# Reschedule of the context load, high/low split and their engine steps ahead of the V projections in a cross-attention block

A Trainium2 kernel in raw Bass, reviewed for correctness before it was run.

## The reference

~~~python
import numpy as np
import jax
import jax.numpy as jnp
def _softmax(x, axis=-1):
    return jax.nn.softmax(x, axis=axis)
def _gelu(x):
    return jax.nn.gelu(x, approximate=True)
def _silu(x):
    return jax.nn.silu(x)
def _sigmoid(x):
    return jax.nn.sigmoid(x)
def _layernorm(x, axis=-1, eps=1e-05):
    m = jnp.mean(x, axis=axis, keepdims=True)
    v = jnp.var(x, axis=axis, keepdims=True)
    return (x - m) / jnp.sqrt(v + eps)
def _scatter_add(tgt, idx, src, axis=0):
    return tgt.at[idx].add(src)
def _segment_sum(src, seg, n):
    return jax.ops.segment_sum(src, seg, n)
kernel_name = 'mk_xattn_seq_d1_seqx_r4_95ed9b'
def setup_inputs(seed: int=0):
    np.random.seed(seed)
    _w = jnp.asarray
    def _rec_inputs():
        import jax
        import jax.numpy as jnp
        _rk = jax.random.key(seed)
        x = 7.22e-05 + 1 * jax.random.normal(jax.random.fold_in(_rk, 1), (4, 512, 512), jnp.float32)
        _lenS = 512 - jax.random.randint(jax.random.fold_in(_rk, 7), (4,), 0, max(1, 512 // 4) + 1, jnp.int32)
        _lenS2 = 512 - jax.random.randint(jax.random.fold_in(_rk, 8), (4,), 0, max(1, 512 // 4) + 1, jnp.int32)
        _ctx_2048P = jax.random.normal(jax.random.fold_in(_rk, 11), (4, 16, 512), jnp.float32)
        _ctx_2048c = jax.random.dirichlet(jax.random.fold_in(_rk, 511), 0.3 * jnp.ones((16,), jnp.float32), (4, 512))
        _ctx_2048t = jnp.einsum('bsk,bkd->bsd', _ctx_2048c, _ctx_2048P)
        _ctx_2048t = _ctx_2048t * jax.lax.rsqrt(jnp.mean(jnp.square(_ctx_2048t)) + 1e-12) * 0.953939
        ctx_2048 = 2.81802e-05 + 1.00001 * (_ctx_2048t + 0.3 * jax.random.normal(jax.random.fold_in(_rk, 611), (4, 512, 512), jnp.float32))
        _validS = jnp.arange(512)[None, :] < _lenS[:, None]
        _validS2 = jnp.arange(512)[None, :] < _lenS2[:, None]
        _causal = jnp.tril(jnp.ones((512, 512), dtype=bool))
        mask_BxS2_bf1 = jnp.ones((4, 512), dtype=bool)
        return (x, ctx_2048, mask_BxS2_bf1)
    x, ctx_2048, mask_BxS2_bf1 = _rec_inputs()
    def _L0_xattn_setup():
        import jax, jax.numpy as jnp
        import numpy as np
        D = 512
        H = 16
        HD = D // H
        INNER = 4 * D
        EPS = 1e-05
        def layer_norm(x, w, b):
            mu = jnp.mean(x, axis=-1, keepdims=True)
            var = jnp.mean(jnp.square(x - mu), axis=-1, keepdims=True)
            return (x - mu) * jax.lax.rsqrt(var + EPS) * w + b
        key = jax.random.key(seed)
        ks = jax.random.split(key, 12)
        B, LQ, LK = (4, 256, 512)
        std = 0.02
        inp = {'hidden_states': jax.random.normal(ks[0], (B, LQ, D), jnp.float32), 'encoder_hidden_states': jax.random.normal(ks[1], (B, LK, D), jnp.float32), 'encoder_attention_mask': jnp.ones((B, LK), dtype=bool), 'ln1_w': jnp.ones((D,), jnp.float32), 'ln1_b': jnp.zeros((D,), jnp.float32), 'q_w': jax.random.normal(ks[2], (D, D), jnp.float32) * std, 'q_b': jnp.zeros((D,), jnp.float32), 'k_w': jax.random.normal(ks[3], (D, D), jnp.float32) * std, 'k_b': jnp.zeros((D,), jnp.float32), 'v_w': jax.random.normal(ks[4], (D, D), jnp.float32) * std, 'v_b': jnp.zeros((D,), jnp.float32), 'cproj_w': jax.random.normal(ks[5], (D, D), jnp.float32) * std, 'cproj_b': jnp.zeros((D,), jnp.float32), 'ln2_w': jnp.ones((D,), jnp.float32), 'ln2_b': jnp.zeros((D,), jnp.float32), 'fc_w': jax.random.normal(ks[6], (D, INNER), jnp.float32) * std, 'fc_b': jnp.zeros((INNER,), jnp.float32), 'proj_w': jax.random.normal(ks[7], (INNER, D), jnp.float32) * std, 'proj_b': jnp.zeros((D,), jnp.float32)}
        return inp
    _L0_xattn_all = _L0_xattn_setup()
    _L0_xattn_in = {k: v for k, v in _L0_xattn_all.items() if k in ('ln1_w', 'ln1_b', 'q_w', 'q_b', 'k_w', 'k_b', 'v_w', 'v_b', 'cproj_w', 'cproj_b', 'ln2_w', 'ln2_b', 'fc_w', 'fc_b', 'proj_w', 'proj_b')}
    del _L0_xattn_all
    return {'x': x, 'ctx_2048': ctx_2048, 'mask_BxS2_bf1': mask_BxS2_bf1, 'L0_xattn_ln1_w': _L0_xattn_in['ln1_w'], 'L0_xattn_ln1_b': _L0_xattn_in['ln1_b'], 'L0_xattn_q_w': _L0_xattn_in['q_w'], 'L0_xattn_q_b': _L0_xattn_in['q_b'], 'L0_xattn_k_w': _L0_xattn_in['k_w'], 'L0_xattn_k_b': _L0_xattn_in['k_b'], 'L0_xattn_v_w': _L0_xattn_in['v_w'], 'L0_xattn_v_b': _L0_xattn_in['v_b'], 'L0_xattn_cproj_w': _L0_xattn_in['cproj_w'], 'L0_xattn_cproj_b': _L0_xattn_in['cproj_b'], 'L0_xattn_ln2_w': _L0_xattn_in['ln2_w'], 'L0_xattn_ln2_b': _L0_xattn_in['ln2_b'], 'L0_xattn_fc_w': _L0_xattn_in['fc_w'], 'L0_xattn_fc_b': _L0_xattn_in['fc_b'], 'L0_xattn_proj_w': _L0_xattn_in['proj_w'], 'L0_xattn_proj_b': _L0_xattn_in['proj_b']}
def reference(x, ctx_2048, mask_BxS2_bf1, L0_xattn_ln1_w, L0_xattn_ln1_b, L0_xattn_q_w, L0_xattn_q_b, L0_xattn_k_w, L0_xattn_k_b, L0_xattn_v_w, L0_xattn_v_b, L0_xattn_cproj_w, L0_xattn_cproj_b, L0_xattn_ln2_w, L0_xattn_ln2_b, L0_xattn_fc_w, L0_xattn_fc_b, L0_xattn_proj_w, L0_xattn_proj_b):
    import jax
    import jax.numpy as jnp
    def _L0_xattn_ref(hidden_states, encoder_hidden_states, encoder_attention_mask, ln1_w, ln1_b, q_w, q_b, k_w, k_b, v_w, v_b, cproj_w, cproj_b, ln2_w, ln2_b, fc_w, fc_b, proj_w, proj_b):
        import jax, jax.numpy as jnp
        import numpy as np
        D = 512
        H = 16
        HD = D // H
        INNER = 4 * D
        EPS = 1e-05
        def layer_norm(x, w, b):
            mu = jnp.mean(x, axis=-1, keepdims=True)
            var = jnp.mean(jnp.square(x - mu), axis=-1, keepdims=True)
            return (x - mu) * jax.lax.rsqrt(var + EPS) * w + b
        B, LQ, _ = hidden_states.shape
        LK = encoder_hidden_states.shape[1]
        residual = hidden_states
        x = layer_norm(hidden_states, ln1_w, ln1_b)
        q = (x @ q_w + q_b).reshape(B, LQ, H, HD).transpose(0, 2, 1, 3)
        k = (encoder_hidden_states @ k_w + k_b).reshape(B, LK, H, HD).transpose(0, 2, 1, 3)
        v = (encoder_hidden_states @ v_w + v_b).reshape(B, LK, H, HD).transpose(0, 2, 1, 3)
        scale = 1.0 / np.sqrt(HD).astype(np.float32)
        scores = jnp.einsum('bhqd,bhkd->bhqk', q, k) * scale
        mask = encoder_attention_mask[:, None, None, :]
        mask_value = jnp.finfo(scores.dtype).min
        scores = jnp.where(mask, scores, mask_value)
        attn = jax.nn.softmax(scores, axis=-1)
        out = jnp.einsum('bhqk,bhkd->bhqd', attn, v)
        out = out.transpose(0, 2, 1, 3).reshape(B, LQ, D)
        out = out @ cproj_w + cproj_b
        hidden = out + residual
        residual = hidden
        y = layer_norm(hidden, ln2_w, ln2_b)
        y = jax.nn.gelu(y @ fc_w + fc_b, approximate=True)
        y = y @ proj_w + proj_b
        return residual + y
    x = _L0_xattn_ref(x, ctx_2048, mask_BxS2_bf1, L0_xattn_ln1_w, L0_xattn_ln1_b, L0_xattn_q_w, L0_xattn_q_b, L0_xattn_k_w, L0_xattn_k_b, L0_xattn_v_w, L0_xattn_v_b, L0_xattn_cproj_w, L0_xattn_cproj_b, L0_xattn_ln2_w, L0_xattn_ln2_b, L0_xattn_fc_w, L0_xattn_fc_b, L0_xattn_proj_w, L0_xattn_proj_b)
    return x
_drawn_inputs = setup_inputs
def setup_inputs(seed=0):
    import zlib
    import numpy as np
    out = dict(_drawn_inputs(seed))
    spreads = {'L0_xattn_ln1_w': (1.0, 0.6),
     'L0_xattn_ln1_b': (0.0, 0.8),
     'L0_xattn_q_b': (0.0, 0.8),
     'L0_xattn_k_b': (0.0, 0.8),
     'L0_xattn_v_b': (0.0, 0.1),
     'L0_xattn_cproj_b': (0.0, 0.1),
     'L0_xattn_ln2_w': (1.0, 0.2),
     'L0_xattn_ln2_b': (0.0, 0.342),
     'L0_xattn_fc_b': (0.0, 0.1),
     'L0_xattn_proj_b': (0.0, 0.1)}
    factors = {'L0_xattn_q_w': 7.391, 'L0_xattn_k_w': 7.323}
    for name, (base, spread) in spreads.items():
        noise = np.random.default_rng([zlib.crc32(name.encode()), seed]).standard_normal(out[name].shape)
        drawn = base * np.exp(spread * noise) if base else spread * noise
        out[name] = jnp.asarray(drawn.astype(out[name].dtype))
    for name, factor in factors.items():
        out[name] = (out[name] * factor).astype(out[name].dtype)
    return out
~~~

## The kernel before

This version deadlocked:

~~~text
DeadlockException: Deadlock detected!
simulate(): machine quiescent with 53 timeline(s) still parked — deadlock:
  core 0 I-1401: parked on DeviceAcquire { device: Engine { engine: PE, component: WAIT_STAGE }, role: OTHER, parts: DeviceParts { mask: 65535, mode: 0 } }
  core 0 I-1401: parked on SemWait { wait: SyncWait { sync_type: semaphore, id: 146, ant_name: Some("s_g_cv"), wait_mode: sem_ge_imm, wait_value: Some(3), wait_reg: None }, receive_overhead_ns: 29 }
  core 0 I-1402: parked on DeviceAcquire { device: Engine { engine: PE, component: WAIT_STAGE }, role: OTHER, parts: DeviceParts { mask: 65535, mode: 0 } }
  core 0 I-1403: parked on DeviceAcquire { device: Engine { engine: PE, component: WAIT_STAGE }, role: OTHER, parts: DeviceParts { mask: 65535, mode: 0 } }
  core 0 I-1405: parked on DeviceAcquire { device: Engine { engine: PE, component: WAIT_STAGE }, role: OTHER, parts: DeviceParts { mask: 65535, mode: 0 } }
  core 0 I-1407: parked on DeviceAcquire { device: Engine { engine: PE, component: WAIT_STAGE }, role: OTHER, parts: DeviceParts { mask: 65535, mode: 0 } }
  core 0 I-1409: parked on DeviceAcquire { device: Engine { engine: PE, component: WAIT_STAGE }, role: OTHER, parts: DeviceParts { mask: 65535, mode: 0 } }
  core 0 I-1410: parked on DeviceAcquire { device: Engine { engine: PE, component: WAIT_STAGE }, role: OTHER, parts: DeviceParts { mask: 65535, mode: 0 } }
[cut]
~~~

Parts that the change does not touch are left out, as marked.

~~~python
import concourse.bass as bass
from concourse import mybir
from contextlib import ExitStack
def cross_attention_block(nc: bass.Bass, x, ctxT, mask, vecs, q_w, k_w, v_w, c_w, c_b, fc_w, pj_w, pj_b, out):
    F32 = mybir.dt.float32
    R = mybir.dt.float32r
    U8 = mybir.dt.uint8
    ALU = mybir.AluOpType
    ACT = mybir.ActivationFunctionType
    AX = mybir.AxisListType
    B = 4
    SCALE = 1.0 / float(32 ** 0.5)
    EPS = 1e-5
    NS = 16
    NF = 16
    NI = 4 * NS
    NJ = B * NF
    ctx = ExitStack()
    with ctx:
        def sb(name, shape, dt):
            return ctx.enter_context(nc.sbuf_tensor(name, shape, dt))
        with nc.sbuf_tensor("SUMS", [128, 4, 512], F32) as SUMS:
            pass
        BIG = sb("BIG", [128, 24576], R)
        with nc.sbuf_tensor("WK", [128, 8192], R) as WK:
            pass
        with nc.sbuf_tensor("Pt", [128, 6, 2, 512], F32) as Pt, nc.sbuf_tensor("HN", [128, 4, 512], F32) as HN:
            pass
        SLX = sb("SLX", [128, 8192], R)
        with nc.sbuf_tensor("RAWY", [128, 2, 4, 512], F32) as RAWY:
            pass
        YT0 = sb("YT0", [128, 2, 4, 512], R)
        with nc.sbuf_tensor("V", [128, 2, 4, 512], F32) as V:
            with nc.sbuf_tensor("CF", [128, 2, 4, 512], F32) as CF:
                pass
            with nc.sbuf_tensor("CV", [128, 2, 4, 512], R) as CV:
                pass
        RW = sb("RW", [128, 2, 1024], F32)
        YT1 = sb("YT1", [128, 2, 4, 512], R)
        HR = sb("HR", [128, 2, 2, 512], R)
# ... lines 41 to 43 left out
        FU = sb("FU", [128, 2, 512], F32)
# ... lines 45 to 60 left out
        WV = [part(BIG, i * 2048, 4) for i in range(2)]
        WKQ = [part(WK, i * 2048, 4) for i in range(4)]
        CT = [[part(BIG, 4096 + (2 * i + s) * 2048, 4) for s in range(2)] for i in range(2)]
        XT = [[part(BIG, 12288 + (2 * i + s) * 2048, 4) for s in range(2)] for i in range(2)]
        QK = [BIG[:, 20480 + i * 1024:20480 + (i + 1) * 1024].rearrange("p (s n) -> p s n", s=2) for i in range(4)]
        WC = [part(BIG, 20480 + i * 2048, 4) for i in range(2)]
        STK = [[part(BIG, 4096 * i + s * 2048, 4) for s in range(2)] for i in (1, 3, 2)]
        AT = [part(BIG, 16384 + s * 2048, 4) for s in range(2)]
        YT = [YT0, YT1]
        LN = [HN, R0, R0, R0]
# ... lines 71 to 76 left out
        PLACE = [(BIG, 1), (BIG, 6), (BIG, 7), (BIG, 4), (BIG, 5), (BIG, 2), (SLX, 0), (SLX, 1), (BIG, 0), (BIG, 3),
# ... lines 78 to 81 left out
        ps = [ctx.enter_context(nc.psum_tensor(f"ps{i}", [128, 2, 512], F32)) for i in range(4)]
        def bank(i):
            return ps[i // 2][:, i % 2, :]
        qs = nc.dram_tensor("qs", (NS, 2, 4, 32, 512), F32, kind="Internal").ap()
        ks = nc.dram_tensor("ks", (NS, 2, 4, 32, 512), F32, kind="Internal").ap()
        hd = nc.dram_tensor("hd", (16, 128, 512), F32, kind="Internal").ap()
        mk = nc.dram_tensor("mk", (B, 512), F32, kind="Internal").ap()
        on = nc.dram_tensor("on", (1, 512), F32, kind="Internal").ap()
# ... lines 90 to 95 left out
        RAW_X = [(3, 0), (2, 1), (0, 2), (2, 2)]
        RAW_C = [(1, 0), (1, 1), (3, 1), (1, 2)]
        S = {}
        for name in ("cst",
# ... lines 100 to 105 left out
            S[name] = ctx.enter_context(nc.semaphore("s_" + name))
        for name, n in (("d_st", 3), ("d_qk", 4), ("d_xr", 4), ("d_hd", 4), ("d_h", 4), ("d_hb", 4), ("d_o", 4), ("d_cv", 4), ("d_w", 2), ("d_hi", 2), ("d_mb", 4)):
            for i in range(n):
                S[f"{name}{i}"] = ctx.enter_context(nc.semaphore(f"s_{name}{i}"))
        for i, parts in enumerate((4, 4, 2, 2)):
            for h in range(parts):
                S[f"d_raw{i}{h}"] = ctx.enter_context(nc.semaphore(f"s_d_raw{i}{h}"))
# ... lines 113 to 126 left out
        PARTS = {}
# ... lines 128 to 141 left out
        ENDS = {i: u for i in PARTS for part in PARTS[i] for u, k in part if k == 3}
        UNITS = [ENDS[i] for i in range(NI) if i in ENDS]
        YT_STEPS = (50, 52, 54, 56)
        def ready(u):
            return "p_un", UNITS.index(u) + 1
        def left(u):
            kind, b, c = u
            return ("a_v" if kind == "v" else "v_cp", 4 * b + c + 1)
        EARLY = 6
        GROUPS = {i: EARLY + i for i in range(NI) if EARLY + i < 4 * NS}
        TURNS = {4 * q + 4 - EARLY: q for q in range(1, NS)}
        def plan_psum():
# ... lines 154 to 176 left out
            for i in range(NI):
# ... lines 178 to 184 left out
                if i in YT_STEPS:
                    ring_b(("yt", YT_STEPS.index(i)))
                if i in GROUPS:
                    group(GROUPS[i])
# ... lines 189 to 192 left out
        PSUM, RA, RB = plan_psum()
        NA, NB = len(RA), len(RB)
# ... lines 195 to 207 left out
        SLABS = (50, 56, 57, 60, 61)
        block = ctx.enter_context(nc.Block())
        @block.sync
        def _(eng):
# ... lines 212 to 243 left out
            def load_lead(s):
                n = s % 2
                if s < 2:
                    sp.wait_ge("p_tr", 12)
                elif s < 14:
                    sp.wait_ge("p_rb", RB[("s1", 16 * (s - 2) + 15)] + 1)
                else:
                    sp.wait_ge(*ready(("v", 3, 3)))
                sp.wait_ge(f"d_qk{s % 4}", 32 * (2 * (s // 4) + 2))
                for h, scr in ((0, qs), (1, ks)):
                    eng.dma_start(lead(s)[:, h, :].bitcast(F32), scr[s, 0].rearrange("j d t -> (j d) t")).then_inc(S[f"d_hi{n}"], 16)
            def load_mask(b):
                if b >= 2:
                    sp.wait_ge("v_rb", RB[("s1", 64 * (b - 1) - 1)] + 1)
                sp.wait_ge("d_mk", 16)
                eng.dma_start(FU[:, b % 2, :], mk[b].partition_broadcast(128)).then_inc(S[f"d_mb{b}"], 16)
            def store_max(q):
                sp.wait_ge("a_ra", RA[("mt", q)] + 1)
                eng.dma_start(STK[q % 3][0].bitcast(F32)[97:98, :, :], mT[:, :].bitcast(F32)).then_inc(S["d_m"], 16)
            def load_context(b):
                if b > 1:
                    sp.wait_ge(*ready(("v", b - 1, 3)))
                for k in range(4):
                    eng.dma_start(CF[:, 1, k, :], cv[b][:, k, :]).then_inc(S[f"d_cv{k}"], 16)
            def load_slab(f):
                n = f % 2
                if f < 2:
                    sp.wait_ge("p_pv", 48)
                else:
                    sp.wait_ge(*lows(f - 2))
                eng.dma_start(RW[:, n, 0:512].rearrange("p (k n) -> p k n", k=4),
                              kp(fc_w)[:, :, f * 128:(f + 1) * 128]).then_inc(S[f"d_w{n}"], 16)
                eng.dma_start(RW[:, n, 512:1024], pj_w[f * 128:(f + 1) * 128, :]).then_inc(S[f"d_w{n}"], 16)
            def ln2_load(b):
                if b == 0:
                    sp.wait_ge(*made(3, 11))
                elif b == 1:
                    sp.wait_ge("p_sm", 1)
                else:
                    sp.wait_ge("p_ym", 4 * (b - 1))
                for c in range(4):
                    sp.wait_ge(f"d_hd{c}", 16 * (b + 1))
                    eng.dma_start(LN[b][:, c, :], hd[4 * b + c]).then_inc(S[f"d_h{c}"], 16)
            for h in range(4):
                eng.dma_start(raw[0][:, h:h + 1, :], kp(v_w)[:, h:h + 1, :]).then_inc(S[f"d_raw0{h}"], 16)
                eng.dma_start(raw[1][:, h:h + 1, :], cv[0][:, h:h + 1, :]).then_inc(S[f"d_raw1{h}"], 16)
            load_raw(2, kp(k_w), 2)
            load_raw(3, xv[0], 2)
            sp.wait_ge("v_lo", 7)
            load_raw(0, kp(q_w), 2)
            sp.wait_ge("v_lo", 8)
            load_raw(1, cv[1], 2)
            eng.dma_start(R2[0:4, 0, 0:128].bitcast(U8), mask).then_inc(S["d_m8"], 16)
            sp.wait_ge("v_mf", 2)
            eng.dma_start(mk, R2[0:4, 1, :]).then_inc(S["d_mk"], 16)
            sp.wait_ge("cst", 3)
            eng.dma_start(on.rearrange("a (p c) -> (a p) c", c=32), ones[0:16, :]).then_inc(S["d_on"], 16)
            eng.dma_start(cbt[:, :], c_b.partition_broadcast(128)).then_inc(S["d_cb"], 16)
            sp.wait_ge("v_lo", 9)
            sp.wait_ge("g_lo", 1)
            load_raw(2, xv[1], 2)
            for b in range(B):
                for g in range(4):
                    store_qk(b, g, 0)
                if b == 2:
                    load_stack(0)
                if b == 0:
                    sp.wait_ge("p_tr", 4)
                    load_raw(3, cv[2], 2)
                if b == 1:
                    sp.wait_ge("g_lo", 5)
                    load_raw(1, cv[3], 2)
                    sp.wait_ge("p_tr", 8)
                    load_raw(2, xv[3], 2)
                if b == 3:
                    store_max(0)
                    load_stack(1)
                for g in range(4):
                    store_qk(b, g, 1)
                    if b == 0 and g == 1:
                        sp.wait_ge("g_lo", 3)
                        load_raw(0, xv[2], 2)
                if b == 1:
                    load_mask(0)
                    load_lead(0)
                    load_lead(1)
            load_lead(2)
            load_stack(2)
            sp.wait_ge("g_xl", 16)
            eng.dma_start(R2[:, :, :], kp(c_w)).then_inc(S["d_wc"], 16)
            for i in range(NI):
                s, kc = divmod(i, 4)
                b = i // 16
                if kc == 0 and s >= 1 and s + 2 < NS:
                    load_stack(s + 2)
                if i in TURNS:
                    store_max(TURNS[i])
                if i % 16 == 0 and b < 3:
                    load_context(b + 1)
                if i in (1, 12, 28):
                    load_mask(1 + (1, 12, 28).index(i))
                if kc == 3 and s + 3 < NS:
                    load_lead(s + 3)
                if i - 1 in ENDS and ENDS[i - 1][0] == "c":
                    u = ENDS[i - 1]
                    sp.wait_ge(*left(u))
                    eng.dma_start(hd[4 * u[1] + u[2]], R2[:, u[2], :]).then_inc(S[f"d_hd{u[2]}"], 16)
                if i % 16 == 11:
                    for c in range(4):
                        if b == 0:
                            sp.wait_ge("v_wc", c + 1)
                        else:
                            sp.wait_ge(f"d_hd{c}", 16 * b)
                        eng.dma_start(R2[:, c, :], xv[b][:, c, :]).then_inc(S[f"d_xr{c}"], 16)
                if i == 28:
                    ln2_load(0)
                if i == 48:
                    load_slab(0)
                    load_slab(1)
                if i in SLABS:
                    load_slab(SLABS.index(i) + 2)
            sp.wait_ge("g_xc", 16)
            eng.dma_start(cbt[:, :], pj_b.partition_broadcast(128)).then_inc(S["d_pb"], 16)
            for i in range(NJ + 1):
                b, f = divmod(i, NF)
                if i >= 1 and f == 0:
                    for c in range(4):
                        sp.wait_ge("v_o", 4 * (b - 1) + c + 1)
                        eng.dma_start(ov[4 * (b - 1) + c], R2[:, c, :]).then_inc(S[f"d_o{c}"], 16)
                if 4 <= i < 8:
                    c = i - 4
                    sp.wait_ge("v_cp", 12 + c + 1)
                    eng.dma_start(hd[12 + c], R2[:, c, :]).then_inc(S[f"d_hd{c}"], 16)
                if 1 <= i < 9:
                    load_slab(i + 6)
                if i == 9:
                    load_slab(15)
                if i < NJ:
                    if f == (8 if b == 0 else 3):
                        for c in range(4):
                            if b == 0:
                                sp.wait_ge(f"d_hd{c}", 64)
                            else:
                                sp.wait_ge(f"d_o{c}", 16 * b)
                            eng.dma_start(R2[:, c, :], hd[4 * b + c]).then_inc(S[f"d_hb{c}"], 16)
                    if b + 1 < B and f == 2:
                        ln2_load(b + 1)
            for c in range(4):
                sp.wait_ge(f"d_o{c}", 64)
        @block.tensor
        def _(eng):
            pe = Lane(eng)
            def mm3(outp, a, b, first, last):
                eng.matmul(outp, a[0], b[0], start=first, stop=False)
                eng.matmul(outp, a[1], b[0], start=False, stop=False)
                return eng.matmul(outp, a[0], b[1], start=False, stop=last)
            def psum(key):
                bk, before = PSUM[key]
                if before:
                    pe.wait_ge(*before)
                return bank(bk)
            def first_V():
                for h in range(4):
                    pe.wait_ge("v_hi", h + 1)
                    pe.wait_ge("a_hi", h + 1)
                    pe.wait_ge("v_lo", 2 * h + 2)
                    for c in range(4):
                        ins = mm3(psum((0, c)), [a[:, h, c * 128:(c + 1) * 128] for a in CT[0]],
                                  [w[:, h, :] for w in WV], h == 0, h == 3)
                        if h == 3:
                            ins.then_inc(S["p_pj"], 1)
            def product(u, k):
                kind, b, c = u
                outp = psum(u) if k == 0 else bank(PSUM[u][0])
                cols_c = slice(c * 128, (c + 1) * 128)
                if kind == "v":
                    pe.wait_ge("g_cv", 4 * b + k - 3)
                    ins = mm3(outp, [CV[:, h, k, cols_c] for h in range(2)], [w[:, k, :] for w in WV], k == 0, k == 3)
                else:
                    pe.wait_ge("v_wc", k + 1)
                    pe.wait_ge("a_ah", 4 * b + k + 1)
                    pe.wait_ge("g_al", 4 * b + k + 1)
                    ins = mm3(outp, [a[:, k, cols_c] for a in AT], [w[:, k, :] for w in WC], k == 0, k == 3)
                if k == 3:
                    ins.then_inc(S["p_un"], 1)
# ... lines 429 to 477 left out
            def s2(i, j):
                s, kc = divmod(i, 4)
                Q_, K_ = STK[s % 3]
# ... lines 481 to 523 left out
            def fc(i):
                b, f = divmod(i, NF)
                sl = slab(f)
                Y = YT[b % 2]
# ... lines 528 to 571 left out
            for i in range(NI):
# ... lines 573 to 580 left out
                if i in YT_STEPS:
                    k = YT_STEPS.index(i)
                    pe.wait_ge("v_nm", 20)
                    y_turn(0, k, psum(("yt", k))).then_inc(S["p_rb"], 1)
# ... lines 585 to 623 left out
        def _(eng):
# ... lines 625 to 657 left out
                if i < 3:
                    act.wait_ge(*made(3, 11))
                else:
                    act.wait_ge("p_pv", i - 2)
                    act.wait_ge(*added((i - 3) // 4, (i - 3) % 4 // 2, j // 2))
                eng.activation(Pt[:, r, j % 2, :], bank(PSUM[("s2", i, j)][0]), ACT.Exp, scale=SCALE).then_inc(S["a_ra"], 1)
            def split_out(s):
                b, g = divmod(s, 4)
                ta = R1[:, 3, :]
                act.wait_ge("g_at", s + 1)
                eng.activation(ta, ta, ACT.Identity, bias=vec[:, 4, g:g + 1]).then_inc(S["a_ab"], 1)
                act.wait_ge("a_ab", s + 1)
                if g == 0:
                    act.wait_ge(*(ready(("c", b - 1, 3)) if b else made(3, 11)))
                eng.activation(AT[0][:, g, :], ta, ACT.Copy).then_inc(S["a_ah"], 1)
            def copy_pv(s):
                act.wait_ge("p_pv", 4 * s + 4)
                if s:
                    act.wait_ge("g_at", s)
                else:
                    act.wait_ge("g_lo", 7)
                eng.activation(R1[:, 0, :], bank(6), ACT.Copy).then_inc(S["a_pv"], 1)
            def copy_v(u):
                kind, b, c = u
                act.wait_ge(*ready(u))
                if b >= 2:
                    act.wait_ge("p_pv", 16 * (b - 1))
                eng.activation(V[:, b % 2, c, :], bank(PSUM[u][0]), ACT.Copy).then_inc(S["a_v"], 1)
            def context_high(b, k):
                act.wait_ge(f"d_cv{k}", 16 * b)
                eng.activation(CV[:, 0, k, :], CF[:, 1, k, :], ACT.Copy).then_inc(S["a_cv"], 1)
            def gelu(i):
                b, f = divmod(i, NF)
                n = i % 2
                g = HN[:, n, :] if i < 12 else R1[:, n, :]
                act.wait_ge("p_fc", i + 1)
                if i < 2:
                    act.wait_ge("p_rb", RB[("yt", 3)] + 1)
                elif i in (12, 13):
                    act.wait_ge("g_at", NS)
                else:
                    act.wait_ge("v_hl", i - 1)
                eng.activation(g, bank(4 + i % 2), ACT.Gelu_apprx_tanh, bias=fcb[:, f:f + 1]).then_inc(S["a_g"], 1)
            eng.dma_start(cols[:, :], vecs).then_inc(S["d_vec"], 16)
            for h in range(4):
                act.wait_ge(f"d_raw1{h}", 16)
                eng.activation(CT[0][0][:, h:h + 1, :], raw[1][:, h:h + 1, :], ACT.Copy).then_inc(S["a_hi"], 1)
            for h in range(2):
                act.wait_ge(f"d_raw2{h}", 16)
                eng.activation(WKQ[0][:, 2 * h:2 * h + 2, :], raw[2][:, 2 * h:2 * h + 2, :], ACT.Copy).then_inc(S["a_hi"], 1)
            act.wait_ge("d_raw01", 32)
            eng.activation(WKQ[2][:, 2:4, :], raw[0][:, 2:4, :], ACT.Copy).then_inc(S["a_hi"], 1)
            for b in range(B):
                for c in range(4 if b == 0 else 0):
                    act.wait_ge(*made(0, c))
                    eng.activation(V[:, 0, c, :], bank(PSUM[(0, c)][0]), ACT.Copy).then_inc(S["a_v"], 1)
                for g in range(4):
                    if b == 0 and g == 2:
                        x_high(0)
                    qk_high(b, g, 0)
                if b < 3:
                    split_ctx(b + 1)
                    if b:
                        x_high(b + 1)
                for g in range(4):
                    if b == 3 and g == 2:
                        copy_maxima(0)
                    qk_high(b, g, 1)
                if b == 0:
                    x_high(1)
            for i in range(NI):
                s, kc = divmod(i, 4)
                b = i // 16
                exp(i, 0)
                exp(i, 1)
                if i in TURNS:
                    copy_maxima(TURNS[i])
                if kc == 1 and s:
                    copy_pv(s - 1)
                exp(i, 2)
                exp(i, 3)
                if i in ENDS and ENDS[i][0] == "v":
                    copy_v(ENDS[i])
                if i >= 5 and kc == 3 and (s - 1) % 4:
                    split_out(s - 1)
                if i >= 5 and kc == 2 and (s - 2) % 4 == 0:
                    split_out(s - 2)
                if b < 3 and i % 16 in (3, 4, 6, 7):
                    context_high(b + 1, (3, 4, 6, 7).index(i % 16))
                if i in YT_STEPS:
                    k = YT_STEPS.index(i)
                    act.wait_ge("v_rb", RB[("yt", k)] + 1)
                    eng.activation(YT0[:, 0, k, :], turned(k), ACT.Copy).then_inc(S["a_xh"], 1)
                if 1 <= i <= 4:
                    act.wait_ge("d_wc", 16)
                    for n in range(4):
                        act.wait_ge(f"d_qk{n}", 256)
                    eng.activation(WC[0][:, i - 1, :], R2[:, i - 1, :], ACT.Copy).then_inc(S["a_wc"], 1)
            copy_pv(NS - 1)
            for i in range(NJ):
                b, f = divmod(i, NF)
                gelu(i)
                if i == 0:
                    split_out(NS - 1)
                if b + 1 < B and 11 <= f < 15:
                    k = f - 11
                    act.wait_ge("v_fu", 16 + 4 * b + k + 1)
                    if k == 0 and b:
                        act.wait_ge("p_fc", 16 * b)
                    elif k == 0:
                        act.wait_ge("p_pv", NI)
                    eng.activation(YT[(b + 1) % 2][:, 0, k, :], FU[:, k % 2, :], ACT.Copy).then_inc(S["a_xh"], 1)
        @block.vector
        def _(eng):
            dve = Lane(eng)
            def statistics(src, slot, n, c):
                eng.bn_stats(st[:, c, :], src[:, c, :]).then_inc(S["v_bn"], 1)
            def variances(slot, n):
                dve.wait_ge("v_bn", 4 * n + 4)
                for c in range(4):
                    eng.bn_aggr(mv[:, slot, c, :], st[:, c, :]).then_inc(S["v_ag"], 1)
                dve.wait_ge("v_ag", 4 * n + 4)
                eng.tensor_scalar(ve[:, slot, :], mv[:, slot, :, 1], EPS, None, ALU.add).then_inc(S["v_ve"], 1)
            def norm(src, slot, n, c):
                dve.wait_ge("g_rs", n + 1)
                eng.tensor_scalar(src[:, c, :], src[:, c, :], mv[:, slot, c, 0:1], rs[:, slot, c:c + 1],
                                  ALU.subtract, ALU.mult).then_inc(S["v_nm"], 1)
            def x_norm(b):
                i, n = RAW_X[b]
                for c in range(4):
                    dve.wait_ge(f"d_raw{i}{c // 2}", 16 * (n + 1))
                    statistics(raw[i], b % 2, b, c)
                variances(b % 2, b)
                for c in range(4):
                    norm(raw[i], b % 2, b, c)
            def x_affine(b):
                dve.wait_ge("d_vec", 16)
                if b == 0:
                    dve.wait_ge("d_mk", 16)
                if b >= 2:
                    dve.wait_ge(*made(b - 2, 11))
                for k in range(4):
                    dve.wait_ge("p_tr", 4 * b + k + 1)
                    if b:
                        dve.wait_ge("g_xl", 4 * (b - 1) + k + 1)
                    eng.tensor_scalar(R2[:, k, :], bank(k), vec[:, 0, k:k + 1], vec[:, 1, k:k + 1],
                                      ALU.mult, ALU.add).then_inc(S["v_fu"], 1)
            def qk_low(b, g, which):
                kq = 8 * b + 4 * which + g
                u = (b, 4 + 4 * which + g)
                dve.wait_ge("d_vec", 16)
                dve.wait_ge("a_qh", kq + 1)
                eng.scalar_tensor_tensor(
                    out=QK[kq % 4][:, 1, :], in0=bank(PSUM[u][0]), scalar=vec[:, 3 - which, g:g + 1],
                    in1=QK[kq % 4][:, 0, :].bitcast(F32), op0=ALU.add, op1=ALU.subtract).then_inc(S["v_ql"], 1)
            def maximum(tile):
                s, n = divmod(tile, 16)
                qc, j = divmod(n, 4)
                dve.wait_ge("p_rb", RB[("s1", tile)] + 1)
                if s >= 2:
                    dve.wait_ge("p_ra", RA[("mt", s - 2)] + 1)
                dve.wait_ge(f"d_mb{s // 4}", 16)
                scores = bank(PSUM[("s1", tile)][0])
                eng.tensor_tensor_reduce(out=scores, in0=scores, in1=FU[:, s // 4 % 2, :], scale=1.0, scalar=-3.4e38, op0=ALU.add,
                                         op1=ALU.max, accum_out=mx[:, s % 2, 4 * j + qc:4 * j + qc + 1]).then_inc(S["v_rb"], 1)
            def residual(u):
                kind, b, c = u
                dve.wait_ge(*ready(u))
                dve.wait_ge("g_xc", 4 * b + c + 1)
                eng.tensor_tensor(R2[:, c, :], bank(PSUM[u][0]), R2[:, c, :], ALU.add).then_inc(S["v_cp"], 1)
            def divide_a(s):
                dve.wait_ge(*summed(s))
                eng.transpose(R1[:, 1, :], bank(PSUM[("sm", s)][0])).then_inc(S["v_rb" if s < NS - 1 else "v_t1"], 1)
            def divide_b(s):
                dve.wait_ge(*(("v_rb", RB[("sm", s)] + 1) if s < NS - 1 else ("v_t1", 1)))
                eng.reciprocal(rc[:, :], R1[:, 1, 0:512:32]).then_inc(S["v_rc"], 1)
# ... lines 834 to 911 left out
            for i in range(NI):
# ... lines 913 to 916 left out
                if i in YT_STEPS:
                    k = YT_STEPS.index(i)
                    dve.wait_ge("p_rb", RB[("yt", k)] + 1)
                    if k >= 2:
# ... lines 921 to 945 left out
                if i in SLABS:
                    split_slab(SLABS.index(i))
            split_slab(5)
            for i in range(NJ + 1):
# ... lines 950 to 988 left out
                        dve.wait_ge("p_ym", 4 * b + k + 1)
                        dve.wait_ge("g_xl", 16 + 4 * b + k + 3)
                        eng.tensor_scalar(FU[:, k % 2, :], bank(6 + f % 2), vec[:, 5, k:k + 1], vec[:, 6, k:k + 1],
                                          ALU.mult, ALU.add).then_inc(S["v_fu"], 1)
        @block.gpsimd
        def _(eng):
            pool = Lane(eng)
            def low(dst, src, high, name):
                eng.tensor_tensor(dst, src, high.bitcast(F32), ALU.subtract).then_inc(S[name], 1)
            def root(slot, n):
                pool.wait_ge("cst", 4)
                pool.wait_ge("v_ve", n + 1)
                eng.tensor_tensor(rs[:, slot, :], ve[:, slot, :], mh[:, :], ALU.pow).then_inc(S["g_rs"], 1)
            def x_low(b):
                for k in range(4):
                    pool.wait_ge("a_xh", 4 * b + k + 1)
                    low(XT[b % 2][1][:, k, :], R2[:, k, :], XT[b % 2][0][:, k, :], "g_xl")
            def ctx_low(b):
                i = RAW_C[b][0]
                for h in range(2):
                    pool.wait_ge("a_hi", 6 + 2 * b + h)
                    low(CT[b % 2][1][:, 2 * h:2 * h + 2, :], raw[i][:, 2 * h:2 * h + 2, :],
                        CT[b % 2][0][:, 2 * h:2 * h + 2, :], "g_lo")
            def context_low(b, k):
                pool.wait_ge("a_cv", 4 * b + k - 3)
                low(CV[:, 1, k, :], CF[:, 1, k, :], CV[:, 0, k, :], "g_cv")
            def out_low(s):
                pool.wait_ge("a_ah", s + 1)
                low(AT[1][:, s % 4, :], R1[:, 3, :], AT[0][:, s % 4, :], "g_al")
            def divide_c(s):
                pool.wait_ge("v_t2", s + 1)
                pool.wait_ge("a_pv", s + 1)
                if s:
                    pool.wait_ge("a_ah", s)
                eng.tensor_tensor(R1[:, 3, :], R1[:, 0, :], R1[:, 2, :], ALU.mult).then_inc(S["g_at"], 1)
            def y_low(b, k):
                pool.wait_ge("a_xh", 16 + 4 * b + k + 1)
                if b == 0:
                    pool.wait_ge(*summed(11))
                low(YT[b % 2][:, 1, k, :], FU[:, k % 2, :] if b else turned(k), YT[b % 2][:, 0, k, :], "g_xl")
            def slab_low(f):
                sl = slab(f)
                for h in range(2):
                    pool.wait_ge("v_sh", 2 * f + h + 1)
                    low(sl[2 * h + 1], RW[:, f % 2, 512 * h:512 * h + 512], sl[2 * h], "g_sl")
            eng.memset(ident[:, :], 0.0).then_inc(S["cst"], 1)
            pool.wait_ge("cst", 1)
            eng.affine_select(out=ident[:, :], in_=ident[:, :], compare_op=ALU.not_equal, fill=1.0, base=0,
                              pattern=[[-1, 128]], channel_multiplier=1).then_inc(S["cst"], 1)
            eng.memset(ones[:, :], 1.0).then_inc(S["cst"], 1)
            eng.memset(mh[:, :], -0.5).then_inc(S["cst"], 1)
            pool.wait_ge("a_hi", 5)
            low(WKQ[1][:, 0:2, :], raw[2][:, 0:2, :], WKQ[0][:, 0:2, :], "g_lo")
            root(0, 0)
            pool.wait_ge("v_hi", 5)
            low(WKQ[3][:, 0:2, :], raw[0][:, 0:2, :], WKQ[2][:, 0:2, :], "g_lo")
            pool.wait_ge("a_hi", 7)
            low(WKQ[3][:, 2:4, :], raw[0][:, 2:4, :], WKQ[2][:, 2:4, :], "g_lo")
            x_low(0)
            root(1, 1)
            ctx_low(1)
            x_low(1)
            for b in (2, 3):
                root(b % 2, b)
                ctx_low(b)
                x_low(b)
            for i in range(NI):
                s, kc = divmod(i, 4)
                b = i // 16
                if kc == 3 and s:
                    divide_c(s - 1)
                if kc % 2:
                    for hp in range(2 if i < 54 else 1):
                        r = (2 * i + hp) % 6
                        pool.wait_ge("a_ra", RA[("s2", i, 2 * hp + 1)] + 1)
                        if s == 0:
                            pool.wait_ge("p_tr", 16)
                        else:
                            pool.wait_ge(*summed(s - 1))
                        if s >= 12:
                            pool.wait_ge(*ready(("v", 3, 3)))
                        eng.tensor_tensor(pair_sums(s)[kc // 2][:, 2 * hp:2 * hp + 2, :], Pt[:, (r - 2) % 6, :, :], Pt[:, r, :, :],
                                          ALU.add).then_inc(S["g_ac"], 1)
                if i >= 5 and kc == 3 and (s - 1) % 4:
                    out_low(s - 1)
                if i >= 5 and kc == 2 and (s - 2) % 4 == 0:
                    out_low(s - 2)
                if b < 3 and i % 16 in (4, 6, 8):
                    for k in {4: (0, 1), 6: (2,), 8: (3,)}[i % 16]:
                        context_low(b + 1, k)
                if i in YT_STEPS:
                    y_low(0, YT_STEPS.index(i))
                if 12 <= i % 16:
                    c = i % 16 - 12
                    pool.wait_ge("d_cb", 16)
                    pool.wait_ge(f"d_xr{c}", 16 * (b + 1))
                    eng.tensor_tensor(R2[:, c, :], R2[:, c, :], cbt[:, :], ALU.add).then_inc(S["g_xc"], 1)
                if i == 41:
                    root(0, 4)
                if i in SLABS and SLABS.index(i) not in (2, 3):
                    slab_low(SLABS.index(i))
            for i in range(NJ):
                b, f = divmod(i, NF)
                if i == 0:
                    divide_c(NS - 1)
                    out_low(NS - 1)
                    slab_low(5)
                if 1 <= i < 10:
                    slab_low(i + 5)
                if i == 13:
                    slab_low(15)
                if f == (8 if b == 0 else 3):
                    for c in range(4):
                        pool.wait_ge("d_pb", 16)
                        pool.wait_ge(f"d_hb{c}", 16 * (b + 1))
                        eng.tensor_tensor(R2[:, c, :], R2[:, c, :], cbt[:, :], ALU.add).then_inc(S["g_hb"], 1)
                if b + 1 < B:
                    if f == 6:
                        root((b + 1) % 2, 5 + b)
                    if 11 <= f < 15:
                        y_low(b + 1, f - 11)
_PRE = "L0_xattn_"
_COLS = ["ln1_w", "ln1_b", "q_b", "k_b", "v_b", "ln2_w", "ln2_b", "fc_b"]
_REST = ["q_w", "k_w", "v_w", "cproj_w", "cproj_b", "fc_w", "proj_w", "proj_b"]
def kernel(**inputs):
    import numpy as _np
    import concourse.bacc as _bacc
    from concourse import mybir as _mybir
    from concourse.bass_utils import run_bass_kernel_spmd as _run
    nc = _bacc.Bacc("TRN2", target_bir_lowering=False, num_devices=1)
    data = {"x": _np.asarray(inputs["x"]),
            "ctxT": _np.asarray(inputs["ctx_2048"]).transpose(0, 2, 1),
            "mask": _np.asarray(inputs["mask_BxS2_bf1"]).view(_np.uint8)}
    data["vecs"] = _np.concatenate([_np.asarray(inputs[_PRE + n]).reshape(-1, 128).T for n in _COLS], axis=1)
    for n in _REST:
        data[n] = _np.asarray(inputs[_PRE + n])
    arrays, args = {}, []
    for n, a in data.items():
        a = _np.ascontiguousarray(a)
        arrays[f"in_{n}"] = a
        args.append(nc.dram_tensor(f"in_{n}", a.shape, _mybir.dt.from_np(a.dtype), kind="ExternalInput").ap())
    args.append(nc.dram_tensor("out_0", (4, 512, 512), _mybir.dt.float32, kind="ExternalOutput").ap())
    cross_attention_block(nc, *args)
    r = _run(nc, [arrays], core_ids=[0])
    return r.results[0]["out_0"]
~~~

## The change

The V projection of the next batch needs its context in float32r high and low halves before TensorE reaches that product. The change issues batch 1's context load before the main loop. It also moves the ScalarE high copies and the GpSimd low subtractions to consecutive earlier steps: 1 to 4 in the first batch, and 3 to 6 of each sixteen in the next two. TensorE's wait on `g_cv` should then be met by work that does not depend on later TensorE instructions.

~~~diff
--- before.py
+++ after.py
@@ -327,8 +327,9 @@
                     load_mask(0)
                     load_lead(0)
                     load_lead(1)
             load_lead(2)
+            load_context(1)
             load_stack(2)
             sp.wait_ge("g_xl", 16)
             eng.dma_start(R2[:, :, :], kp(c_w)).then_inc(S["d_wc"], 16)
             for i in range(NI):
@@ -337,9 +338,9 @@
                 if kc == 0 and s >= 1 and s + 2 < NS:
                     load_stack(s + 2)
                 if i in TURNS:
                     store_max(TURNS[i])
-                if i % 16 == 0 and b < 3:
+                if i in (16, 32):
                     load_context(b + 1)
                 if i in (1, 12, 28):
                     load_mask(1 + (1, 12, 28).index(i))
                 if kc == 3 and s + 3 < NS:
@@ -741,10 +742,11 @@
                 if i >= 5 and kc == 3 and (s - 1) % 4:
                     split_out(s - 1)
                 if i >= 5 and kc == 2 and (s - 2) % 4 == 0:
                     split_out(s - 2)
-                if b < 3 and i % 16 in (3, 4, 6, 7):
-                    context_high(b + 1, (3, 4, 6, 7).index(i % 16))
+                t = i if b == 0 else i % 16 - 2
+                if b < 3 and 1 <= t < 5:
+                    context_high(b + 1, t - 1)
                 if i in YT_STEPS:
                     k = YT_STEPS.index(i)
                     act.wait_ge("v_rb", RB[("yt", k)] + 1)
                     eng.activation(YT0[:, 0, k, :], turned(k), ACT.Copy).then_inc(S["a_xh"], 1)
@@ -1072,10 +1074,11 @@
                 if i >= 5 and kc == 3 and (s - 1) % 4:
                     out_low(s - 1)
                 if i >= 5 and kc == 2 and (s - 2) % 4 == 0:
                     out_low(s - 2)
-                if b < 3 and i % 16 in (4, 6, 8):
-                    for k in {4: (0, 1), 6: (2,), 8: (3,)}[i % 16]:
+                t = i if b == 0 else i % 16 - 2
+                if b < 3 and 2 <= t < 5:
+                    for k in ((0, 1), (2,), (3,))[t - 2]:
                         context_low(b + 1, k)
                 if i in YT_STEPS:
                     y_low(0, YT_STEPS.index(i))
                 if 12 <= i % 16:
~~~

## The check

The check is the build for the chip, then a run in the instruction-level simulator with its race detector on. The run must end, and the outputs must be finite and agree with the reference within bounds. The ways it can end:

A. it passes
B. a data race: two accesses to the same memory (SBUF, PSUM or DRAM) that nothing orders, a PSUM bank conflict among them
C. a semaphore race: a wait that different increments can meet, or an increment or clear that is not ordered with a wait and can change what the wait sees
D. deadlock or hang: instructions wait on each other for ever, whether the build finds the cycle, the simulator stops, or the run times out
E. NaN or inf turns up in an output or on the way
F. wrong values: finite, but they differ from the reference by more than the check allows
G. a read of memory that was never written or still holds another tile's data, or an access out of bounds
H. the build refuses the kernel: no space, an operand or instruction that the hardware rules do not allow, or a check of the builder such as low-precision accumulation
I. the chip stops the program with an error

## The review, before the run

**The old cycle.** TensorE was parked on `g_cv` >= 3. In `pe.wait_ge("g_cv", 4 * b + k - 3)` that is b=1, k=2. TensorE issues in order, so it had already passed k=0 and k=1.
- Old k=1 came from GpSimd step 4, after ScalarE's step 4 `context_high`, which follows `exp(4, 3)`. So everything up to those two points was reachable before the stuck product.
- Old k=2 needed ScalarE step 6, and GpSimd step 5 with its `summed(0)` wait.

**New supply, batch 1.** ScalarE produces k=0..3 at i=1,2,3,4. GpSimd produces k=0,1 at i=2, k=2 at i=3 and k=3 at i=4.
- The last one needs ScalarE step 4 and GpSimd step 4, which is what the old k=1 needed and got.
- All four waits (1 to 4) are therefore met, whatever the hidden TensorE order is.

**New waits from moving earlier.** ScalarE at i=1 waits for `d_cv0`.
- `load_context(1)` has no wait of its own and follows `load_lead(2)`, which needs only early s1 tiles and stored q/k.
- The old ScalarE step 1 waited on `d_wc`, which comes later in the same queue, so the new wait is weaker.
- GpSimd step 2 now waits on ScalarE step 2. `exp(5)` is the first to need GpSimd step 3's adds, so no loop closes.

**Later batches.** For b=1, ScalarE splits at 19 to 22 and GpSimd at 20, 21 and 22.
- GpSimd 21 first waits for `summed(4)`. ScalarE 22 first does `copy_maxima(6)`. `exp(22)` needs GpSimd 19's adds and `exp(23)` needs GpSimd 21's.
- These close without a cycle if the first batch-2 V product sits at about step 23 or later. `PARTS` and the TensorE loop body are not shown, so this is the least certain place. The two-step offset in `t` suggests it mirrors the product schedule.

**Counts.** `1 <= t < 5` gives k=0..3 once per b in 0..2, so `a_cv` reaches 12. The tuple `((0, 1), (2,), (3,))[t - 2]` gives four lows per b, so `g_cv` reaches 12. Waits run to 4*3+3-3 = 12. `load_context` runs for 1 (hoisted), 2 (i=16) and 3 (i=32), so each `d_cv{k}` reaches 48 against a wait of `16 * b`.

**CF and CV share memory.** Raw context lands in `CF[:, 1]`, the high half goes to `CV[:, 0]`, and the low half is written in place over `CF[:, 1]`.
- Low waits for `a_cv`, and the product waits for `g_cv`.
- The next load waits for `ready(("v", b - 1, 3))`. High's overwrite of `CV[:, 0]` is ordered through `d_cv{k}`. This is safe.

**Hoisted load against the prologue.** It no longer sits behind `sp.wait_ge("g_xl", 16)`, so `CF[:, 1]` must be unused earlier.
- By allocation order its address is later `HR`, which appears to be a late buffer.
- The raw slots look to be `RAWY`, `R0` and `R1`: `copy_pv` guards `R1` with `g_lo` 7, leads wait for `p_tr` 12, and pair sums wait for `p_tr` 16. V of batch 0 uses `V[:, 0]`. No overlap was found, though the `raw` list itself is hidden.

**WC copies.** ScalarE still does them at i=1..4 behind `d_wc` and `d_qk`, now after the context copy. The buffers are disjoint.

**Shapes, dtypes, numerics, PSUM.** These are unchanged; only issue positions move. No new operand, bank or uninitialised read appears.

**Remaining risk.** The old run stopped early in the main loop, so later steps of this schedule were not exercised by it. Another late cycle or an unordered pair in the hidden parts is possible.

Chances: A 0.65, B 0.08, C 0.02, D 0.17, E 0.01, F 0.04, G 0.01, H 0.01, I 0.01.

Forecast: A

## The result

The version failed with a data race.

~~~text
RaceCondition: Single-core race (core 0)
WRITE(R1) without proper synchronization with prior op READ(R1) which is Pool instruction #54, but this WRITE is only synchronized with Pool instructions through #51.
Prior Instruction I-7650 :  PL TensorTensor wait:S[s_a_ah]>=1 out=[dt.float32r@BIG_set+18432:[[24576, 128], [1, 512]]] in=[dt.float32@R1_set+1536:[[2048, 128], [1, 512]], dt.float32@BIG_set+16384:[[24576, 128], [1, 512]]] op=AluOpType.subtract  update:S[s_g_al]++1
Current Instruction I-7653 :  PL TensorTensor wait:S[s_a_pv]>=2 out=[dt.float32@R1_set+1536:[[2048, 128], [1, 512]]] in=[dt.float32@R1_set:[[2048, 128], [1, 512]], dt.float32@R1_set+1024:[[2048, 128], [1, 512]]] op=AluOpType.mult  update:S[s_g_at]++1
~~~

## The repair

A later version passed the same check. Against the failing version:

~~~diff
--- before.py
+++ after.py
@@ -1015,19 +1015,19 @@
                 pool.wait_ge("a_cv", 4 * b + k - 3)
                 low(CV[:, 1, k, :], CF[:, 1, k, :], CV[:, 0, k, :], "g_cv")
             def out_low(s):
                 pool.wait_ge("a_ah", s + 1)
                 low(AT[1][:, s % 4, :], R1[:, 3, :], AT[0][:, s % 4, :], "g_al")
             def divide_c(s):
                 pool.wait_ge("v_t2", s + 1)
                 pool.wait_ge("a_pv", s + 1)
                 if s:
-                    pool.wait_ge("a_ah", s)
+                    pool.wait_ge("g_al", s)
                 eng.tensor_tensor(R1[:, 3, :], R1[:, 0, :], R1[:, 2, :], ALU.mult).then_inc(S["g_at"], 1)
             def y_low(b, k):
                 pool.wait_ge("a_xh", 16 + 4 * b + k + 1)
                 if b == 0:
                     pool.wait_ge(*summed(11))
                 low(YT[b % 2][:, 1, k, :], FU[:, k % 2, :] if b else turned(k), YT[b % 2][:, 0, k, :], "g_xl")
             def slab_low(f):
                 sl = slab(f)
                 for h in range(2):
~~~

## Why

**The pair.** Two GpSimd helpers share `R1[:, 3, :]`.
- `out_low(s)` reads it: `low(AT[1][:, s % 4, :], R1[:, 3, :], AT[0][:, s % 4, :], "g_al")`.
- `divide_c(s)` overwrites it: `eng.tensor_tensor(R1[:, 3, :], R1[:, 0, :], R1[:, 2, :], ALU.mult)`.

So `divide_c(s)` must follow `out_low(s - 1)`. Its guard was `pool.wait_ge("a_ah", s)`. `a_ah` counts ScalarE's copies into `AT[0]` in `split_out`, so it orders the write after ScalarE's use of the slot. It says nothing about GpSimd's own read, whose completion is counted by `g_al`. `out_low(s - 1)` itself already waits for `a_ah` >= s, so the guard is met before that read even starts.

**Matching the message.** I-7650 waits for `s_a_ah` >= 1, writes `BIG_set+18432` (16384 + 2048, `AT[1]` with index 0) and reads `R1_set+1536` (slot 3). That is `out_low(0)`. I-7653 waits for `s_a_pv` >= 2 and writes `R1_set+1536`. That is `divide_c(1)`, the first trip with `s` nonzero and so the first that can meet the fault.

**The trips.** `out_low(0)` needs kc == 2 with s - 2 = 0, so i = 10. `divide_c(1)` needs kc == 3 with s = 2, so i = 11. Nothing lies between them in the GpSimd code.

**Why #51 and #54.** Counting the GpSimd instructions in the printed block gives 33 before the loop. The loop then adds:

| i | instructions | total |
|---|---|---|
| 1 | 2 pair sums | 35 |
| 2 | 2 context lows | 37 |
| 3 | 2 pair sums, 1 context low | 40 |
| 4 | 1 context low | 41 |
| 5 | 2 pair sums | 43 |
| 7 | `divide_c(0)`, 2 pair sums | 46 |
| 9 | 2 pair sums | 48 |
| 10 | `out_low(0)` | 49 |

The tool's numbers are five higher, for a reason not shown, but the distance agrees: 49 - 46 = 54 - 51. `divide_c(1)` waits for `v_t2` >= 2, which appears to lead back through the sums of strip 1 to the pair sums at i = 7. That ordering stops three instructions short of the read. The `v_t2` producer is in lines left out, so this link is inferred.

**The change did not create it.** Neither helper was edited, and the order of i = 10 and i = 11 is the same before and after. The earlier version stopped with TensorE waiting for `g_cv` >= 3. The third `g_cv` increment came from GpSimd's context low at i = 6, so GpSimd never reached i = 10. Moving the context work removed that stop and exposed the race.

**The repair.** The one changed line is `pool.wait_ge("g_al", s)`. `out_low` adds one per call in order of `s`, so `g_al` >= s means `out_low(0)` to `out_low(s - 1)` have completed. The old ordering is kept, since each `out_low` waits for the matching `a_ah`. It cannot block itself: `out_low(s - 1)` always precedes `divide_c(s)` in GpSimd order, including `out_low(14)` at i = 63 before `divide_c(15)` after the loop. It adds a true completion ordering, so it does not merely hide the report. The later version passed.

**Not settled.** Whether later trips would also have been reported is not run. The a_ah wait is absent from the printed I-7653, perhaps because `Lane` drops a wait already met; `Lane` is not shown.

## On a chip

Probably little harm: the Trainium skill's GPSIMD Engine Reference says each core serves its own 16 partitions and starts the next instruction only after finishing its share of the last, and here the read and the overwrite cover the same partitions. The danger that page measures is reading partitions that a different core wrote. No chip run of this pair is shown, so this rests on the page and the code's access patterns.

## The review in hindsight

The miss is in the closing step: "Another late cycle or an unordered pair in the hidden parts is possible." The review had rightly noticed that the old run stopped early, so later steps had never been exercised. It then placed a possible unordered pair in the hidden parts, although the GpSimd block was printed in full and held the pair.

"These are unchanged; only issue positions move" was right about shapes, dtypes, numerics and PSUM, but the review did not check the unchanged waits of `divide_c`, which the earlier run had never reached. `R1` was considered only for the hoisted load and the raw slots; slot 3 was not traced from `divide_c` through `split_out` and `out_low` to the next `divide_c`.

Listing the readers of slot 3 would have shown it. ScalarE reads it and increments `a_ah`; GpSimd reads it and increments `g_al`; of these two, the next writer waits only for `a_ah`. At i = 10 and i = 11 the read and the overwrite are adjacent in GpSimd order.

The deadlock analysis of batch 1 held: the run got past the first-batch stop.

## What to carry to other kernels

When an earlier version stopped in a deadlock, everything past that stop is unchecked by that run, so review the unedited code beyond it as if it were new. For each reused buffer slot, list every reader with the semaphore it increments, and check that the next writer is ordered after the completion of each of them, including a reader on the writer's own engine. A wait on the reader's input says nothing about the reader's completion, and this race detector did not take program order on GpSimd as an ordering.
